# A change to a kernel

A Trainium2 kernel in Tile for eight cores. Each change is traced through the code before it is run; then its result is given, and at the end why.

## The inputs

From the reference program:

~~~python
kernel_name = 'mk_macaron_d1_jaxref_r2_1cf9a4'
~~~

The reference program's inputs, by name, type and shape, before any split over the cores:

~~~text
L0_attn_x: bfloat16 [4, 2048, 512]
L0_attn_ln_w: bfloat16 [512]
L0_attn_ln_b: bfloat16 [512]
L0_attn_W_in: bfloat16 [2048, 512]
L0_attn_W_conv: bfloat16 [1024, 4]
L0_attn_b_conv: bfloat16 [1024]
L0_attn_W_xproj: bfloat16 [64, 1024]
L0_attn_W_dt: bfloat16 [1024, 32]
L0_attn_b_dt: bfloat16 [1024]
L0_attn_A_log: bfloat16 [1024, 16]
L0_attn_D_skip: bfloat16 [1024]
L0_attn_W_out: bfloat16 [512, 1024]
L0_ffn_W_r: bfloat16 [512, 512]
L0_ffn_W_k: bfloat16 [512, 512]
L0_ffn_W_v: bfloat16 [512, 512]
L0_ffn_mu_r: bfloat16 [512]
L0_ffn_mu_k: bfloat16 [512]
~~~

## The kernel

This version passes the check below.

~~~python
import numpy as np
import concourse.bass as bass
from concourse import mybir
from concourse.libnrt import (
    PhysicalAddress,
    get_dma_mask_from_physical,
    logical_to_physical_core_id,
)
BF = mybir.dt.bfloat16
F32 = mybir.dt.float32
ALU = mybir.AluOpType
ACT = mybir.ActivationFunctionType
POOL = mybir.EngineType.Pool
SP = mybir.EngineType.SP
P = 128
L = 2048
D = 512
TS = [512, 512, 512, 512]
NCH = len(TS)
OFF = [sum(TS[:c]) for c in range(NCH)]
TM = max(TS)
HM = TM // 2
N = 16
EPS = 1e-5
GRP = 4
NG = N // GRP
def input_shard_spec():
    b = ("core_a", "core_b")
    return {
        "L0_attn_x": (b, None, None),
        "L0_attn_W_conv": ("hbm", None),
        "L0_attn_b_conv": ("hbm",),
        "L0_attn_W_xproj": (None, "hbm"),
        "L0_attn_W_dt": ("hbm", None),
        "L0_attn_b_dt": ("hbm",),
        "L0_attn_A_log": ("hbm", None),
        "L0_attn_D_skip": ("hbm",),
    }
def _narrow(mask, n):
    out = 0
    for i in range(16):
        if mask >> i & 1 and n:
            out |= 1 << i
            n -= 1
    return out
def _phys(logical):
    return logical_to_physical_core_id(logical)
class Arm:
    def __init__(self, arm):
        self.arm = arm
        self.rank = arm.logical % 8
        self.base = arm.logical - self.rank
        self.h = self.rank % 2
        self.b = self.rank // 2
    def phys(self, rank):
        return PhysicalAddress.from_phys(_phys(self.base + rank), node_id=self.arm.node_id_4)
    def mask(self, src, dst, n):
        s, d = _phys(self.base + src), _phys(self.base + dst)
        if s == d:
            return _narrow(0xFFFF, n)
        return _narrow(get_dma_mask_from_physical(s, d), n)
    def dst(self, rank, n):
        pa = self.phys(rank)
        return dict(pid=pa.pnc, routing_id=pa.rid, dma_engine_mask=self.mask(self.rank, rank, n))
def kernel(tc, ins, outs):
    nc = tc.nc
    from contextlib import ExitStack
    with ExitStack() as st:
        K(tc, nc, ins, outs, st).run()
DG = (P + 1) * GRP
NE = 8
AHEAD_A = 5
AHEAD_X = 3
BUDGET = 1300
LAG = 6
class K:
    def __init__(self, tc, nc, ins, outs, st):
        self.tc, self.nc, self.ins, self.out, self.st = tc, nc, ins, outs[0], st
        self.x1r, self.fr, self.xts = {}, {}, {}
        self.used = 0
    def run(self):
        tc, nc, st = self.tc, self.nc, self.st
        self.W = st.enter_context(tc.tile_pool(name="w", bufs=1))
        self.S = st.enter_context(tc.tile_pool(name="s", bufs=2))
        self.PS = st.enter_context(tc.tile_pool(name="ps", bufs=2, space=bass.MemoryType.PSUM))
        self.DR = st.enter_context(tc.tile_pool(name="dr", bufs=2, space=bass.MemoryType.DRAM))
        W = self.W
        self.xn_all = [W.tile([P, 2, 4 * HM], BF, name=f"xn_all{c}") for c in range(2)]
        self.dbl_in = [W.tile([P, TM // P, 64], F32, name=f"dbl_in{c}") for c in range(3)]
        self.y_all = [W.tile([P, 2, 4 * HM], BF, name=f"y_all{c}") for c in range(2)]
        self.halo_in = [W.tile([P, 4], BF, name=f"halo_in{c}") for c in range(NCH + 1)]
        self.obuf = self.DR.tile([8, NCH, P, HM // P, D], BF, name="obuf", bufs=1)
        nc.gpsimd.memset(self.halo_in[0][:], 0.0)
        shared = [t[:] for t in self.xn_all + self.dbl_in + self.y_all + self.halo_in]
        shared.append(self.obuf[:])
        with tc.collective(replica_groups=[list(range(8))], shared_outs=shared, sems=5 * NCH + 2) as cc:
            self.cc = cc
            with tc.manual_schedule():
                self.body()
    def sem(self, kind, c):
        return self.cc.sems["xdyho".index(kind) * NCH + c]
    def late_sem(self, kind):
        return self.cc.sems[5 * NCH + "yo".index(kind)]
    def wk(self, shape, dtype, name="wk"):
        return self.PS.tile(shape, dtype, name=name, tag="wk", bufs=3)
    def setup(self):
        nc, W, S, ins = self.nc, self.W, self.S, self.ins
        pid = nc.sync.partition_id()
        h = pid % 2
        self.h = h
        self.load_x(0)
        x = ins["L0_attn_x"]
        hx = S.tile([P, D], BF, name="hx", tag="th_b", bufs=2)
        nc.sync.dma_start(out=hx[0:1, :], in_=x[0][TS[0] // 2 - 1:TS[0] // 2, :])
        hy = S.tile([P, D], BF, name="hy", tag="u", bufs=2)
        def nat(src, shape, eng):
            t = S.tile(shape, BF, name="nat", tag="hh", bufs=4)
            eng.dma_start(out=t[:], in_=src)
            return t
        def sq(key):
            return ins[key][:].rearrange("(j p) c -> p j c", p=P)
        def raw(name, key, n, eng):
            t = W.tile([P, n], BF, name=name + "_b")
            eng.dma_start(out=t[:], in_=ins[key][:].rearrange("(k p) -> p k", p=P))
            return t
        muk_b = raw("muk", "L0_ffn_mu_k", 4, nc.scalar)
        mur_b = raw("mur", "L0_ffn_mu_r", 4, nc.scalar)
        natk = nat(sq("L0_ffn_W_k"), [P, 4, D], nc.scalar)
        natr = nat(sq("L0_ffn_W_r"), [P, 4, D], nc.sync)
        tab = np.zeros((8, P, 1), np.float32)
        for r in range(8):
            tab[r, :, 0] = r % 2
        tab = nc.inline_tensor(tab, name="half_masks")
        hm = W.tile([P, 1], F32, name="hm")
        nc.sync.dma_start(out=hm[:], in_=tab[bass.ds(pid, 1)].squeeze(0))
        natv = nat(sq("L0_ffn_W_v"), [P, 4, D], nc.sync)
        def src_in(z):
            return ins["L0_attn_W_in"][bass.ds(h * D + z * 2 * D, D), :].rearrange("(j p) c -> p j c", p=P)
        nat0 = nat(src_in(0), [P, 4, D], nc.sync)
        for c in range(1, NCH):
            nc.sync.dma_start(out=hy[c - 1:c, :], in_=x[0][bass.ds(h * (TS[c] // 2) + OFF[c] - 1, 1), :])
        ident32 = S.tile([P, P], F32, name="ident32", bufs=1, tag="x2")
        nc.gpsimd.memset(ident32[:], 0.0)
        nc.gpsimd.affine_select(out=ident32[:], in_=ident32[:], compare_op=ALU.not_equal, fill=1.0,
                                base=0, pattern=[[-1, P]], channel_multiplier=1)
        self.ident = W.tile([P, P], BF, name="ident")
        nc.gpsimd.tensor_copy(self.ident[:], ident32[:])
        self.state = W.tile([P, 4, N], F32, name="state")
        nc.gpsimd.memset(self.state[:], 0.0)
        self.mhalf = W.tile([P, 2], F32, name="mhalf")
        nc.gpsimd.memset(self.mhalf[:], -0.5)
        self.junk = W.tile([P, 1], F32, name="junk")
        self.carry = W.tile([P, 4, 3], BF, name="carry")
        nc.gpsimd.memset(self.carry[:], 0.0)
        def f32(src, n, name):
            t = W.tile([P, n], F32, name=name)
            nc.vector.tensor_copy(t[:], src[:])
            return t
        def one_minus(src, name):
            t = W.tile([P, 4], F32, name=name)
            nc.vector.tensor_scalar(out=t[:], in0=src[:], scalar1=-1.0, scalar2=1.0, op0=ALU.mult, op1=ALU.add)
            return t
        muk = f32(muk_b, 4, "muk")
        muk1 = one_minus(muk, "muk1")
        mur = f32(mur_b, 4, "mur")
        mur1 = one_minus(mur, "mur1")
        self.nev = 0
        xt = self.xts[0]
        nb = TS[0] // 2 // P
        norms = [self.norm(xt[:, i, :], "_f", fast=True) for i in range(nb)] + [self.norm(hx[0:1, :], "_b", 1, True)]
        for _ in range(2):
            got = [next(g) for g in norms]
        lnw_b = raw("lnw", "L0_attn_ln_w", 4, nc.gpsimd)
        lnb_b = raw("lnb", "L0_attn_ln_b", 4, nc.gpsimd)
        wcb = W.tile([P, 4, 4], BF, name="wcb")
        nc.gpsimd.dma_start(out=wcb[:], in_=ins["L0_attn_W_conv"][:].rearrange("(k p) j -> p k j", p=P))
        bconv_b = raw("bconv", "L0_attn_b_conv", 4, nc.gpsimd)
        natx = S.tile([P, D], BF, name="natx", tag="u", bufs=2)
        nc.gpsimd.dma_start(out=natx[0:64, :], in_=ins["L0_attn_W_xproj"][:])
        natd = W.tile([P, 4, 32], BF, name="natd")
        nc.gpsimd.dma_start(out=natd[:], in_=ins["L0_attn_W_dt"][:].rearrange("(k p) r -> p k r", p=P))
        alb = W.tile([P, 4, N], BF, name="alb")
        nc.gpsimd.dma_start(out=alb[:], in_=ins["L0_attn_A_log"][:].rearrange("(k p) n -> p k n", p=P))
        bdt_b = raw("bdt", "L0_attn_b_dt", 4, nc.gpsimd)
        dsk_b = raw("dsk", "L0_attn_D_skip", 4, nc.gpsimd)
        def evac(out, in_, scale=None, eng=None):
            self.nev += 1
            e = eng or ("a" if self.nev % 2 else "v")
            if e == "a":
                if scale is None:
                    nc.scalar.copy(out=out, in_=in_)
                else:
                    nc.scalar.activation(out, in_, ACT.Identity, scale=scale)
            else:
                if scale is None:
                    nc.vector.tensor_copy(out, in_)
                else:
                    nc.vector.tensor_scalar(out=out, in0=in_, scalar1=scale, scalar2=None, op0=ALU.mult)
        def transpose_in(natt, emit):
            for k in range(4):
                ps = self.wk([P, 4 * P], BF)
                for j in range(4):
                    nc.tensor.transpose(out=ps[:, j * P:(j + 1) * P], in_=natt[:, j, k * P:(k + 1) * P],
                                        identity=self.ident[:])
                emit(k, ps)
        self.wrm, self.wrp, self.wkm, self.wkp, self.wv = (
            W.tile([P, 4, D], BF, name=n) for n in ("wrm", "wrp", "wkm", "wkp", "wv"))
        def two(dm, dp, m, m1):
            def emit(k, ps):
                evac(dm[:, k, :], ps[:], m[:, k:k + 1], "a")
                evac(dp[:, k, :], ps[:], m1[:, k:k + 1], "v")
            return emit
        transpose_in(natk, two(self.wkm, self.wkp, muk, muk1))
        got = [next(g) for g in norms]
        self.xb0, xb8 = got[:nb], got[nb]
        self.halo = W.tile([P, 4, NCH], BF, name="halo")
        def to_halo(xb, n, c):
            ps = self.wk([P, 4, 8], BF)
            for k in range(4):
                nc.tensor.transpose(out=ps[:, k, 0:n], in_=xb[:, k * P:(k + 1) * P], identity=self.ident[:n, :n])
            nc.vector.tensor_copy(self.halo[:, :, c:c + n], ps[:, :, 0:n])
        to_halo(xb8, 1, 0)
        nc.vector.tensor_scalar(out=self.halo[:, :, 0], in0=self.halo[:, :, 0], scalar1=hm[:, 0:1], scalar2=None,
                                op0=ALU.mult)
        self.xnT0 = S.tile([P, 4, HM + 1], BF, name="xnT", tag="xnT_f", bufs=1)
        nc.scalar.copy(out=self.xnT0[:, :, 0:1], in_=self.halo[:, :, 0:1])
        for i in range(nb):
            self.to_channels(self.xb0[i], i, self.xnT0[:, :, 1:])
        nat1 = nat(src_in(1), [P, 4, D], nc.sync)
        transpose_in(natr, two(self.wrm, self.wrp, mur, mur1))
        self.win = W.tile([P, 4, 2, D], BF, name="win")
        self.bin = W.tile([P, 2, 4], F32, name="bin")
        def rest():
            for k in range(4):
                ps = self.wk([P, 4 * P], BF)
                for j in range(4):
                    nc.tensor.transpose(out=ps[:, j * P:(j + 1) * P], in_=natv[:, j, k * P:(k + 1) * P],
                                        identity=self.ident[:])
                evac(self.wv[:, k, :], ps[:], 0.25)
                if k % 2:
                    yield
            lnw = f32(lnw_b, 4, "lnw")
            yield from self.norm_rows(hy, to_halo)
            while not self.ffn_done:
                yield
            yield from project(0, nat0, lnw)
            self.A = W.tile([P, 4, N], F32, name="A")
            nc.scalar.activation(self.A[:], alb[:], ACT.Exp)
            while not self.sent:
                yield
            yield from project(1, nat1, lnw, False)
            yield from rest_of()
        def project(z, natt, lnw, wait=True):
            bps = self.PS.tile([P, 4], F32, name="bps", tag="yp", bufs=1)
            for k in range(4):
                ps = self.wk([P, 4 * P], BF)
                for j in range(4):
                    nc.tensor.transpose(out=ps[:, j * P:(j + 1) * P], in_=natt[:, j, k * P:(k + 1) * P],
                                        identity=self.ident[:])
                raw_t = S.tile([P, D], BF, name="raww", tag="th_b", bufs=2)
                nc.vector.tensor_copy(raw_t[:], ps[:])
                nc.scalar.activation(self.win[:, k, z, :], ps[:], ACT.Identity, scale=lnw[:, k:k + 1])
                def bias(k=k, raw_t=raw_t, bps=bps, z=z):
                    for j in range(4):
                        nc.tensor.matmul(bps[:, j:j + 1], raw_t[:, j * P:(j + 1) * P], lnb_b[:, k:k + 1],
                                         start=(k == 0 and j == 0), stop=(k == 3), skip_group_check=True)
                    if k == 3:
                        nc.vector.tensor_copy(self.bin[:, z, :], bps[:])
                if wait:
                    yield
                bias()
        def rest_of():
            wc = f32(wcb[:].rearrange("p k j -> p (k j)"), 16, "wc")
            self.bconv = f32(bconv_b, 4, "bconv")
            self.convd = W.tile([P, 4, 4, P], BF, name="convd")
            for k in range(4):
                for j in range(4):
                    nc.vector.tensor_scalar(out=self.convd[:, k, j, :], in0=self.ident[:],
                                            scalar1=wc[:, 4 * k + j:4 * k + j + 1],
                                            scalar2=1.0, op0=ALU.mult, op1=ALU.mult)
            self.wx = W.tile([P, 4, 64], BF, name="wx")
            ps = self.wk([P, 4, 64], BF)
            for k in range(4):
                nc.tensor.transpose(out=ps[:, k, :], in_=natx[0:64, k * P:(k + 1) * P], identity=self.ident[:64, :64])
            nc.vector.tensor_copy(self.wx[:], ps[:])
            self.wdt = W.tile([32, 4, P], BF, name="wdt")
            ps = self.wk([32, 4, P], BF)
            for k in range(4):
                nc.tensor.transpose(out=ps[:, k, :], in_=natd[:, k, :], identity=self.ident[:])
            nc.vector.tensor_copy(self.wdt[:], ps[:])
            self.warm(8)
            nc.vector.tensor_scalar(out=self.A[:], in0=self.A[:], scalar1=-1.0, scalar2=None, op0=ALU.mult)
            self.bdt = f32(bdt_b, 4, "bdt")
            dsk = f32(dsk_b, 4, "dsk")
            self.dskd = W.tile([P, 4, P], BF, name="dskd")
            for k in range(4):
                nc.vector.tensor_scalar(out=self.dskd[:, k, :], in0=self.ident[:], scalar1=dsk[:, k:k + 1],
                                        scalar2=1.0, op0=ALU.mult, op1=ALU.mult)
            yield
        self.sent = self.ffn_done = self.swapped = False
        return rest()
    def norm_rows(self, hy, to_halo):
        for xb in self.norm(hy[0:NCH - 1, :], "_b", NCH - 1, True):
            yield
        to_halo(xb, NCH - 1, 1)
    def preload(self, func):
        self.nc.scalar.activation(self.junk[:], self.mhalf[:, 0:1], func)
    def late(self):
        nc, W, S = self.nc, self.W, self.S
        self.wout = W.tile([P, 2, 4, D], BF, name="wout")
        ts = []
        for o in range(2):
            off = self.h * D if o == 0 else (1 - self.h) * D
            t = S.tile([P, 4, D], BF, name="nat", tag=("y", "x2")[o], bufs=1)
            nc.sync.dma_start(out=t[:], in_=self.ins["L0_attn_W_out"][:, bass.ds(off, D)].rearrange(
                "(j p) c -> p j c", p=P))
            ts.append(t)
        zero = S.tile([P, DG], BF, name="zero", tag="th_b", bufs=2)
        nc.gpsimd.memset(zero[:], 0.0)
        self.dz = [self.DR.tile([NG * TM // P, P * DG], BF, name=f"dz{i}", bufs=1) for i in range(2)]
        for i in (1, 0):
            nc.sync.dma_start(out=self.dz[i][:].rearrange("r (t s) -> t r s", s=DG),
                              in_=zero[:].unsqueeze(1).to_broadcast([P, NG * TM // P, DG]))
        for _ in range(4):
            yield
        for o in range(2):
            for k in range(4):
                ps = self.wk([P, D], BF)
                for j in range(4):
                    nc.tensor.transpose(out=ps[:, j * P:(j + 1) * P], in_=ts[o][:, j, k * P:(k + 1) * P],
                                        identity=self.ident[:])
                nc.scalar.copy(out=self.wout[:, o, k, :], in_=ps[:])
                yield
    def load_x(self, c):
        nc, H = self.nc, TS[c] // 2
        xt = self.S.tile([P, HM // P, D], BF, name="xt", tag="xt", bufs=1)
        src = self.ins["L0_attn_x"][0][bass.ds(self.h * H + OFF[c], H), :].rearrange("(i p) d -> p i d", p=P)
        nc.sync.dma_start(out=xt[:, 0:H // P, :], in_=src)
        self.xts[c] = xt
    def mm(self, out, lhsT, rhs, **kw):
        self.used += rhs.free_size() if hasattr(rhs, "free_size") else int(np.prod(rhs.shape[1:]))
        self.nc.tensor.matmul(out, lhsT, rhs, **kw)
    def tp(self, **kw):
        self.used += P
        self.nc.tensor.transpose(**kw)
    def stats(self, a, who, p=P):
        nc = self.nc
        bs = self.S.tile([P, 6], F32, name="bs", tag="bs" + who, bufs=2)
        mv = self.S.tile([P, 2], F32, name="mv", tag="mv" + who, bufs=3)
        nc.vector.bn_stats(out=bs[:p, :], in_=a)
        nc.vector.bn_aggr(out=mv[:p, :], in_=bs[:p, :])
        return mv
    def norm(self, a, who, p=P, fast=False):
        nc = self.nc
        mv = self.stats(a, who, p)
        r = self.S.tile([P, 3], F32, name="rr", tag="rr" + who, bufs=2)
        eng = nc.vector if fast else nc.gpsimd
        yield
        eng.tensor_scalar(out=r[:p, 1:2], in0=mv[:p, 1:2], scalar1=EPS, scalar2=1.0, op0=ALU.add, op1=ALU.mult)
        nc.gpsimd.tensor_tensor(out=r[:p, 0:1], in0=r[:p, 1:2], in1=self.mhalf[:p, 0:1], op=ALU.pow)
        xb = self.S.tile([P, D], BF, name="xb", tag="xb" + who, bufs=2)
        if not fast:
            eng.tensor_scalar(out=r[:p, 2:3], in0=r[:p, 0:1], scalar1=mv[:p, 0:1], scalar2=-1.0,
                              op0=ALU.mult, op1=ALU.mult)
        yield
        if fast:
            nc.vector.tensor_scalar(out=xb[:p, :], in0=a, scalar1=mv[:p, 0:1], scalar2=r[:p, 0:1],
                                    op0=ALU.subtract, op1=ALU.mult)
        else:
            nc.scalar.activation(xb[:p, :], a, ACT.Identity, scale=r[:p, 0:1], bias=r[:p, 2:3])
        yield xb[:p, :]
    def to_channels(self, src, i, dst):
        nc = self.nc
        ps = self.wk([P, 4, P], BF)
        for k in range(4):
            self.tp(out=ps[:, k, :], in_=src[:, k * P:(k + 1) * P], identity=self.ident[:])
        nc.scalar.copy(out=dst[:, :, i * P:(i + 1) * P], in_=ps[:])
    def ffn(self, xnT, H, fast, emit, who):
        nc, S = self.nc, self.S
        nb, mg = H // P, 512 // H
        ka = S.tile([P, 4, HM], BF, name="ka", tag="ka" + who, bufs=1)
        krs = []
        def square(m, kr):
            eng = nc.vector if fast else nc.gpsimd
            eng.tensor_tensor(out=ka[:, m:m + mg, :H], in0=kr, in1=kr, op=ALU.mult)
        for m2 in range(0, 4, mg):
            ps = self.wk([P, mg, H], F32)
            for mi in range(mg):
                m = m2 + mi
                for k in range(4):
                    self.mm(ps[:, mi, :], self.wkm[:, k, m * P:(m + 1) * P], xnT[:, k, 1:H + 1],
                                     start=(k == 0), stop=False)
                for k in range(4):
                    self.mm(ps[:, mi, :], self.wkp[:, k, m * P:(m + 1) * P], xnT[:, k, 0:H],
                                     start=False, stop=(k == 3))
                if mi % (mg // 2) == mg // 2 - 1 and mi < mg - 1:
                    yield "hold"
            kr = S.tile([P, mg * H], BF, name="kr", tag="kr" + who, bufs=1)
            kr = kr[:].rearrange("p (m t) -> p m t", m=mg)
            nc.scalar.activation(kr, ps[:], ACT.Relu)
            yield
            square(m2, kr)
        ths = []
        for i in range(nb):
            ps = self.wk([P, D], F32)
            for k in range(4):
                self.mm(ps[:], xnT[:, k, 1 + i * P:1 + (i + 1) * P], self.wrm[:, k, :],
                                 start=(k == 0), stop=False)
            yield "hold"
            for k in range(4):
                self.mm(ps[:], xnT[:, k, i * P:(i + 1) * P], self.wrp[:, k, :], start=False, stop=(k == 3))
            th = S.tile([P, D], BF, name="th", tag="th" + who, bufs=2)
            nc.scalar.activation(th[:], ps[:], ACT.Tanh, scale=0.5)
            ths.append(th)
            yield
        def block(i):
            ps = self.wk([P, D], F32)
            for k in range(4):
                self.mm(ps[:], ka[:, k, i * P:(i + 1) * P], self.wv[:, k, :], start=(k == 0), stop=(k == 3))
            yield "hold"
            if not fast:
                for _ in range(4):
                    yield "hold"
            g = S.tile([P, D], F32, name="g", tag="g" + who, bufs=2 if who == "_f" else 1)
            nc.vector.scalar_tensor_tensor(out=g[:], in0=ths[i][:], scalar=1.0, in1=ps[:], op0=ALU.add, op1=ALU.mult)
            yield
            yield from emit(i, g)
        self.ffn_done = True
        yield from self.stagger([block(i) for i in range(nb)], 1 if fast else 3)
    def stagger(self, gens, gap):
        live, step = [], 0
        while gens or live:
            if gens and step % gap == 0:
                live.append(gens.pop(0))
            said = []
            for g in list(live):
                w = next(g, "end")
                if w == "end":
                    live.remove(g)
                else:
                    said.append(w)
            if said or gens:
                yield "hold" if "hold" in said else None
            step += 1
    def front(self, c, fast=False):
        nc, S, tc, cc = self.nc, self.S, self.tc, self.cc
        T = TS[c]
        H, nb, nt = T // 2, T // 2 // P, T // P
        eng = nc.vector if fast else nc.gpsimd
        xt = self.xts[c]
        def start(i):
            norm = self.norm(xt[:, i, :], "_f")
            next(norm)
            yield
            next(norm)
            for _ in range(5):
                yield
            xb = next(norm)
            yield
            self.to_channels(xb, i, xnT[:, :, 1:])
            yield
        if c == 0:
            xnT = self.xnT0
        else:
            xnT = S.tile([P, 4, HM + 1], BF, name="xnT", tag="xnT_f", bufs=1)
            nc.scalar.copy(out=xnT[:, :, 0:1], in_=self.halo[:, :, c:c + 1])
            yield from self.stagger([start(i) for i in range(nb)], 1)
        x1r = S.tile([P, HM // P, D], BF, name="x1r", tag="x1r", bufs=3)
        self.x1r[c] = x1r
        xs_flat = S.tile([P, 4 * HM], BF, name="xs_own", tag="xs_own", bufs=1)[:, :4 * H]
        xs_own = xs_flat.rearrange("p (k t) -> p k t", k=4)
        def emit(i, g):
            eng.tensor_tensor(out=g[:], in0=g[:], in1=xt[:, i, :], op=ALU.add)
            if not fast:
                for _ in range(4):
                    yield
            mv = self.stats(g[:], "_f")
            yield
            sc = S.tile([P, 8], F32, name="sc", tag="sc", bufs=2)
            xb = S.tile([P, D], BF, name="xb", tag="xb_f", bufs=2)
            ts, pool = eng.tensor_scalar, nc.gpsimd
            def power(o, i_):
                pool.tensor_tensor(out=sc[:, o:o + 1], in0=sc[:, i_:i_ + 1], in1=self.mhalf[:, 0:1], op=ALU.pow)
            ts(out=sc[:, 6:7], in0=mv[:, 1:2], scalar1=EPS, scalar2=1.0, op0=ALU.add, op1=ALU.mult)
            power(0, 6)
            if fast:
                yield
            ts(out=sc[:, 1:2], in0=mv[:, 1:2], scalar1=sc[:, 0:1], scalar2=sc[:, 0:1], op0=ALU.mult, op1=ALU.mult)
            ts(out=sc[:, 7:8], in0=sc[:, 1:2], scalar1=EPS, scalar2=1.0, op0=ALU.add, op1=ALU.mult)
            power(2, 7)
            if fast:
                yield
            eng.tensor_tensor(out=sc[:, 3:4], in0=sc[:, 0:1], in1=sc[:, 2:3], op=ALU.mult)
            if fast:
                nc.vector.tensor_scalar(out=xb[:], in0=g[:], scalar1=mv[:, 0:1], scalar2=sc[:, 3:4],
                                        op0=ALU.subtract, op1=ALU.mult)
            else:
                ts(out=sc[:, 6:7], in0=sc[:, 3:4], scalar1=mv[:, 0:1], scalar2=-1.0, op0=ALU.mult, op1=ALU.mult)
            pool.tensor_scalar(out=sc[:, 4:5], in0=sc[:, 0:1], scalar1=1.0, scalar2=1.0, op0=ALU.add, op1=ALU.mult)
            pool.tensor_scalar(out=sc[:, 5:6], in0=sc[:, 0:1], scalar1=mv[:, 0:1], scalar2=-1.0,
                               op0=ALU.mult, op1=ALU.mult)
            if not fast:
                for _ in range(5):
                    yield
                nc.scalar.activation(xb[:], g[:], ACT.Identity, scale=sc[:, 3:4], bias=sc[:, 6:7])
            yield
            self.to_channels(xb, i, xs_own)
            nc.scalar.activation(x1r[:, i, :], g[:], ACT.Identity, scale=sc[:, 4:5], bias=sc[:, 5:6])
            yield
        yield from self.ffn(xnT, H, fast, emit, "_f")
        if c + 1 < NCH:
            self.load_x(c + 1)
        yield
        xf = self.xn_all[c % 2][:, :, :4 * H]
        xa = xf.rearrange("p f (k t) -> p f k t", k=4)
        for arm in tc.SwitchCoreId([POOL], n=128):
            a = Arm(arm)
            for r in (a.rank ^ 1, a.rank):
                cc.remote_dma(xf[:, a.h], xs_flat, remote_sem=self.sem("x", c), **a.dst(r, NE))
        cc.wait_inc(self.sem("x", c), 2 * NE, acquire=[xf])
        if fast:
            self.preload(ACT.Silu)
            self.sent = True
        for _ in range(5):
            yield
        xs = S.tile([P, 4, TM + 3], BF, name="xs", tag="xs", bufs=1)
        xc, zs, de, uT = [], [], [], []
        nc.scalar.copy(out=xs[:, :, 0:3], in_=self.carry[:])
        for m in range(4):
            ps = self.wk([P, 2, H], F32)
            for k in range(4):
                self.mm(ps[:], self.win[:, k, 0, m * P:(m + 1) * P], xa[:, :, k, :],
                                 start=(k == 0), stop=(k == 3))
            nc.scalar.activation(xs[:, m, 3:3 + T].rearrange("p (f t) -> p f t", f=2), ps[:], ACT.Identity,
                                 bias=self.bin[:, 0, m:m + 1])
            yield
        nc.scalar.copy(out=self.carry[:], in_=xs[:, :, T:T + 3])
        def batch(mm, act):
            pss = []
            yield "want"
            for m in range(4):
                if m == 3:
                    yield "lock"
                    act(0, pss[0])
                ps = self.wk([P, T], F32)
                mm(m, ps)
                pss.append(ps)
                if m < 2:
                    yield "lock"
            for m in range(1, 4):
                act(m, pss[m])
            yield
        def conv(m, ps):
            for j in range(4):
                self.mm(ps[:], self.convd[:, m, j, :], xs[:, m, j:j + T], start=(j == 0), stop=(j == 3))
        def silu_x(m, ps):
            t = S.tile([P, TM], BF, name="xc", tag="xc", bufs=6)
            nc.scalar.activation(t[:, :T], ps[:], ACT.Silu, bias=self.bconv[:, m:m + 1])
            xc.append(t[:, :T])
        yield from batch(conv, silu_x)
        ps = self.wk([P, nt, 64], F32)
        for tb in range(nt):
            for k in range(4):
                self.mm(ps[:, tb, :], xc[k][:, tb * P:(tb + 1) * P], self.wx[:, k, :],
                                 start=(k == 0), stop=(k == 3))
        mine = S.tile([P, TM // P, 64], F32, name="mine", tag="u", bufs=2)[:, :nt]
        nc.scalar.copy(out=mine, in_=ps[:])
        yield
        yield
        di = self.dbl_in[c % 3][:, :nt]
        for arm in tc.SwitchCoreId([POOL], n=128):
            a = Arm(arm)
            cc.remote_dma(di, mine, remote_sem=self.sem("d", c), **a.dst(a.rank ^ 1, NE))
        cc.wait_inc(self.sem("d", c), NE, acquire=[di])
        def zin(m, ps):
            for k in range(4):
                self.mm(ps[:].rearrange("p (f t) -> p f t", f=2), self.win[:, k, 1, m * P:(m + 1) * P],
                                 xa[:, :, k, :], start=(k == 0), stop=(k == 3))
        def silu_z(m, ps):
            t = S.tile([P, TM], BF, name="zs", tag="zs", bufs=6)
            nc.scalar.activation(t[:, :T], ps[:], ACT.Silu, bias=self.bin[:, 1, m:m + 1])
            zs.append(t[:, :T])
        if fast:
            self.preload(ACT.Softplus)
        else:
            yield from batch(zin, silu_z)
        yield
        dbl = S.tile([P, TM // P, 64], BF, name="dbl", tag="dbl", bufs=2)
        nc.vector.tensor_tensor(out=dbl[:, :nt], in0=mine, in1=di, op=ALU.add)
        yield
        ps = self.wk([64, nt, P], BF)
        for tb in range(nt):
            self.tp(out=ps[:, tb, :], in_=dbl[:, tb, :], identity=self.ident[:])
        dT = S.tile([P, TM], BF, name="dT", tag="kr_f", bufs=1)[0:64]
        nc.scalar.copy(out=dT[:, :T], in_=ps[:].rearrange("r b t -> r (b t)"))
        cd = self.DR.tile([N, TM], BF, name="cd", bufs=2)
        nc.sync.dma_start(out=cd[:, :T], in_=dT[48:64, :T])
        bd, cr = [], []
        if c > 0:
            dz = self.dz[c % 2]
            for tb in range(nt):
                nc.sync.dma_start(out=dz[:].rearrange("(g b) (t s) -> t b g s", g=NG, s=DG)[:, tb, :, 0:GRP],
                                  in_=dbl[:, tb, 32:48].rearrange("p (g n) -> p g n", n=GRP))
        def bc(g):
            t = S.tile([P, TM * GRP], BF, name="bd", tag="bd", bufs=5)
            if c == 0:
                t = t[:].rearrange("p (b n t) -> p b n t", n=GRP, t=P)
                for tb in range(nt):
                    nc.gpsimd.affine_select(
                        out=t[:, tb],
                        in_=dbl[:, tb, 32 + g * GRP:32 + (g + 1) * GRP].unsqueeze(2).to_broadcast([P, GRP, P]),
                        pattern=[[0, GRP], [-1, P]], compare_op=ALU.is_equal, fill=0.0, base=0, channel_multiplier=1)
                t = t.rearrange("p b n t -> p b t n")
            else:
                nb4 = TM // P
                t = t[:].rearrange("p (b t n) -> p b t n", n=GRP, t=P)
                nc.sync.dma_start(out=t[:, :nt].rearrange("p b t n -> p b (t n)"),
                                  in_=dz[g * nb4:g * nb4 + nt, 0:P * P * GRP].rearrange("b (t f) -> t b f", t=P))
            bd.append(t)
            t = S.tile([P, GRP, TM], BF, name="cr", tag="cr", bufs=5)
            nc.sync.dma_start(out=t[:, :, :T], in_=cd[g * GRP:(g + 1) * GRP, :T].partition_broadcast(P))
            cr.append(t)
        self.fr[c] = (xc, zs, de, uT, bd, cr, bc)
        for g in range(NG if fast else 1):
            bc(g)
        yield
        def dtp(m, ps):
            self.mm(ps[:], self.wdt[:, m, :], dT[0:32, :T], start=True, stop=True)
        def softplus(m, ps):
            t = S.tile([P, TM], BF, name="de", tag="de", bufs=6)
            nc.scalar.activation(t[:, :T], ps[:], ACT.Softplus, bias=self.bdt[:, m:m + 1])
            de.append(t[:, :T])
        if fast:
            ps = self.wk([P, T], F32)
            dtp(0, ps)
            softplus(0, ps)
            self.preload(ACT.Exp)
        else:
            yield from batch(dtp, softplus)
        def turn(m):
            if not fast and m == 0:
                for _ in range(4):
                    yield
            u = S.tile([P, TM], BF, name="u", tag="u", bufs=2)[:, :T]
            nc.vector.tensor_tensor(out=u, in0=de[m], in1=xc[m], op=ALU.mult)
            yield
            if not fast:
                yield
            ps = self.wk([P, nt, P], BF)
            for tb in range(nt):
                self.tp(out=ps[:, tb, :], in_=u[:, tb * P:(tb + 1) * P], identity=self.ident[:])
            t = S.tile([P, TM // P, P], BF, name="uT", tag="uT", bufs=6)
            if fast and m == 0:
                nc.vector.tensor_copy(t[:, :nt], ps[:])
            else:
                nc.scalar.copy(out=t[:, :nt], in_=ps[:])
            uT.append(t)
            yield
        def later():
            yield "want"
            pss = []
            for m in range(1, 4):
                pss.append(self.wk([P, T], F32))
                dtp(m, pss[-1])
            for m in range(1, 4):
                softplus(m, pss[m - 1])
            yield
            yield from self.stagger([turn(m) for m in range(1, 4)], 1)
            yield from batch(zin, silu_z)
        if fast:
            yield from turn(0)
            self.later = later
        else:
            yield from self.stagger([turn(m) for m in range(4)], 1)
    def scan(self):
        nc, S, tc, cc = self.nc, self.S, self.tc, self.cc
        its = [(c, m, n) for c in range(NCH) for m in range(4) for n in range(N)]
        dA, px, hh, accs, yps, ys = {}, {}, {}, [], {}, {}
        fronts, backs = [], [self.later(), self.late()]
        s0 = {}
        def entry(c, m):
            de = self.fr[c][2][m]
            d0 = S.tile([P, 1 + N], F32, name="d0", tag="d0", bufs=2)
            nc.scalar.copy(out=d0[:, 0:1], in_=de[:, 0:1])
            nc.scalar.activation(d0[:, 1:], self.A[:, m, :], ACT.Exp, scale=d0[:, 0:1])
            t = S.tile([P, N], BF, name="s0", tag="s0", bufs=2)
            nc.gpsimd.tensor_tensor(out=t[:], in0=d0[:, 1:], in1=self.state[:, m, :], op=ALU.mult)
            s0[c, m] = t
        def ex(g):
            c, m, n = its[g]
            t = S.tile([P, TM], F32, name="dA", tag="dA", bufs=AHEAD_A + 1)[:, :TS[c]]
            nc.scalar.activation(t, self.fr[c][2][m], ACT.Exp, scale=self.A[:, m, n:n + 1])
            dA[g] = t
        def dbx(g):
            c, m, n = its[g]
            uT, bd = self.fr[c][3:5]
            t = self.PS.tile([P, TM], F32, name="px", tag="px", bufs=4)[:, :TS[c]]
            nt = TS[c] // P
            few = sum(recent[-2:])
            for tb in [0] * (0 if few >= 1024 else 1 if few >= 512 else 2) + list(range(nt)):
                nc.tensor.matmul(t[:, tb * P:(tb + 1) * P], uT[m][:, tb, :], bd[n // GRP][:, tb, :, n % GRP],
                                 start=True, stop=True)
                if tb == nt - 1 and c and m:
                    nc.tensor.matmul(t[:, 0:1], self.ident[:], s0[c, m][:, n:n + 1], start=False, stop=True,
                                     skip_group_check=True)
            px[g] = t
        def acc(g):
            c, m, n = its[g]
            xc, zs = self.fr[c][0:2]
            if n == 0:
                yps[c, m] = self.PS.tile([P, TM], F32, name="yp", tag="yp", bufs=1)[:, :TS[c]]
                nc.tensor.matmul(yps[c, m], self.dskd[:, m, :], xc[m], start=True, stop=False)
            nc.tensor.matmul(yps[c, m], self.ident[:], hh[g][:, n % GRP, :], start=False, stop=(n == N - 1))
        def gate(c, m):
            H = TS[c] // 2
            if m == 0:
                ys[c] = S.tile([P, 2, 4 * HM], BF, name="y", tag="y", bufs=1)[:, :, :4 * H]
            nc.vector.tensor_tensor(out=ys[c][:, :, m * H:(m + 1) * H], in0=yps[c, m].rearrange("p (f t) -> p f t", f=2),
                                    in1=self.fr[c][1][m].rearrange("p (f t) -> p f t", f=2), op=ALU.mult)
        def swap(c, k0=0, k1=4):
            H = TS[c] // 2
            ya, y = self.y_all[c % 2][:, :, k0 * H:k1 * H], ys[c][:, :, k0 * H:k1 * H]
            sem = self.late_sem("y") if k0 else self.sem("y", c)
            for arm in tc.SwitchCoreId([POOL], n=128):
                a = Arm(arm)
                cc.remote_dma(ya[:, 1], y[:, 1 - a.h], remote_sem=sem, **a.dst(a.rank ^ 1, NE))
                cc.remote_dma(ya[:, 0], y[:, a.h], remote_sem=sem, **a.dst(a.rank, NE))
            cc.wait_inc(sem, 2 * NE, acquire=[ya])
        said = {id(fronts): None, id(backs): None}
        def run(gens):
            other = backs if gens is fronts else fronts
            if said[id(other)] == "lock":
                return False
            if said[id(gens)] == "want" and said[id(other)] == "hold":
                return False
            while gens:
                said[id(gens)] = next(gens[0], "end")
                if said[id(gens)] != "end":
                    return True
                gens.pop(0)
            said[id(gens)] = None
            return False
        def flush(gens):
            other = backs if gens is fronts else fronts
            while gens:
                if not run(gens) and gens:
                    run(other)
        tasks = []
        def due(g, f):
            tasks.append((g, f))
        def do_tasks(g):
            while True:
                ready = [t for t in tasks if t[0] <= g]
                if not ready:
                    return
                t = min(ready, key=lambda t: t[0])
                tasks.remove(t)
                t[1]()
        total, credit = len(its), 0
        recent = [0, 0]
        for g in range(AHEAD_A):
            ex(g)
        for g in range(AHEAD_X):
            dbx(g)
        for g in range(total):
            c, m, n = its[g]
            i = g % (4 * N)
            if i == 0 and c + 1 < NCH:
                fronts.append(self.front(c + 1))
            if i == 4 * N - AHEAD_A - 1:
                print("DBG", c, [getattr(b,"__name__",0) for b in backs])
                flush(fronts)
            if c and n == 4 and m < 3:
                entry(c, m + 1)
            if g + AHEAD_A < total:
                ex(g + AHEAD_A)
            if g + AHEAD_X < total:
                dbx(g + AHEAD_X)
            if n % GRP == 0:
                hh[g] = S.tile([P, GRP * TM], BF, name="hh", tag="hh", bufs=4)[:, :GRP * TS[c]].rearrange(
                    "p (j t) -> p j t", j=GRP)
            else:
                hh[g] = hh[g - 1]
            nc.vector.tensor_tensor_scan(out=hh[g][:, n % GRP, :], data0=dA.pop(g), data1=px.pop(g),
                                         initial=self.state[:, m, n:n + 1] if c and m == 0 else 0.0, op0=ALU.mult, op1=ALU.add)
            if n % GRP == GRP - 1:
                q = n // GRP
                if c + 1 < NCH:
                    nc.gpsimd.tensor_copy(self.state[:, m, q * GRP:(q + 1) * GRP], hh[g][:, :, TS[c] - 1])
                eng = nc.vector if g >= total - 9 else nc.gpsimd
                eng.tensor_tensor(out=hh[g], in0=hh[g], in1=self.fr[c][5][q][:, :, :TS[c]], op=ALU.mult)
                for j in range(GRP):
                    due(g + LAG + (j if q else 3 + j // 2), lambda k=g - GRP + 1 + j: acc(k))
                if m == 3 and q and c + 1 < NCH:
                    due(max(g + 1, g - i + 4 * N - AHEAD_A), lambda c=c, q=q: self.fr[c + 1][6](q))
                if n == N - 1:
                    due(g + LAG + GRP + 1, lambda c=c, m=m: gate(c, m))
                    if c == NCH - 1 and m == 2:
                        def send(c=c):
                            flush(backs)
                            swap(c, 0, 3)
                            backs.append(self.wait(4 * N))
                            backs.append(self.back(c, True))
                        due(g + LAG + GRP + 3, send)
                    elif c == NCH - 1 and m == 3:
                        def send(c=c):
                            swap(c, 3, 4)
                            self.swapped = True
                        due(g + LAG + GRP + 3, send)
                    elif m == 3:
                        def send(c=c):
                            swap(c)
                            backs.append(self.wait(4))
                            backs.append(self.back(c))
                        due(g + LAG + GRP + 3, send)
            do_tasks(g)
            credit = min(credit + BUDGET, BUDGET)
            def step(gens):
                before = self.used
                run(gens)
                return self.used - before
            self.used = 0
            if c < NCH - 1:
                run(fronts)
                more = i % 2 == 0 and i < 24 or i % 8 == 7
                if more:
                    run(fronts)
                if not more or g < 24:
                    run(backs)
            else:
                for _ in range(2):
                    if credit > 0:
                        credit -= step(backs)
            recent.append(self.used)
        do_tasks(1 << 30)
        flush(backs)
    def wait(self, n):
        for _ in range(n):
            yield
    def back(self, c, fast=False):
        nc, S, tc, cc = self.nc, self.S, self.tc, self.cc
        T = TS[c]
        H, nb = T // 2, T // 2 // P
        eng = nc.vector if fast else nc.gpsimd
        ya = self.y_all[c % 2][:, :, :4 * H].rearrange("p o (k t) -> p o k t", k=4)
        x1r = self.x1r.pop(c)
        xnT = S.tile([P, 4, HM + 1], BF, name="xnT", tag="xnT_b", bufs=1)
        x2 = S.tile([P, HM // P, D], F32, name="x2", tag="x2", bufs=1)
        def halo():
            last = S.tile([P, 4], BF, name="last", tag="last", bufs=2)
            nc.scalar.copy(out=last[:], in_=xnT[:, :, H])
            if not fast:
                yield
            for arm in tc.SwitchCoreId([POOL], n=128):
                a = Arm(arm)
                to = c if a.h == 0 else c + 1
                if to < NCH:
                    cc.remote_dma(self.halo_in[to][:], last[:], remote_sem=self.sem("h", to), **a.dst(a.rank ^ 1, 4))
        def project(ps, i, ks, stop):
            for o in range(2):
                for k in ks:
                    self.mm(ps[:], ya[:, o, k, i * P:(i + 1) * P], self.wout[:, o, k, :],
                                     start=False, stop=stop and o == 1 and k == ks[-1])
                if o == 0 and len(ks) > 1:
                    yield "hold"
        def start(i):
            ps = self.wk([P, D], F32)
            self.mm(ps[:], self.ident[:], x1r[:, i, :], start=True, stop=False)
            if fast:
                yield from project(ps, i, range(3), False)
                while not self.swapped:
                    yield "hold"
                if i == nb - 1:
                    self.warm(10)
                yield from project(ps, i, [3], True)
                norm = self.norm(ps[:], "_b", fast=True)
                next(norm)
                nc.scalar.copy(out=x2[:, i, :], in_=ps[:])
                yield "hold"
                next(norm)
                yield "hold"
                xb = next(norm)
                yield
                self.to_channels(xb, i, xnT[:, :, 1:])
                if i == nb - 1:
                    yield from halo()
                yield
                return
            else:
                yield from project(ps, i, range(4), True)
                yield "hold"
                xb = S.tile([P, D], BF, name="xb", tag="xb_b", bufs=2)
                sm = S.tile([P, 6], F32, name="sm", tag="rr_b", bufs=2)
                ts = nc.gpsimd.tensor_scalar
                nc.scalar.activation(x2[:, i, :], ps[:], ACT.Identity, accum_out=sm[:, 0:1])
                ts(out=sm[:, 1:2], in0=sm[:, 0:1], scalar1=-1.0 / D, scalar2=1.0, op0=ALU.mult, op1=ALU.mult)
                for _ in range(4):
                    yield
                nc.scalar.activation(xb[:], x2[:, i, :], ACT.Square, bias=sm[:, 1:2], accum_out=sm[:, 2:3])
                ts(out=sm[:, 3:4], in0=sm[:, 2:3], scalar1=1.0 / D, scalar2=EPS, op0=ALU.mult, op1=ALU.add)
                nc.gpsimd.tensor_tensor(out=sm[:, 4:5], in0=sm[:, 3:4], in1=self.mhalf[:, 0:1], op=ALU.pow)
                nc.gpsimd.tensor_tensor(out=sm[:, 5:6], in0=sm[:, 4:5], in1=sm[:, 1:2], op=ALU.mult)
                for _ in range(5):
                    yield
                nc.scalar.activation(xb[:], x2[:, i, :], ACT.Identity, scale=sm[:, 4:5], bias=sm[:, 5:6])
                yield
            self.to_channels(xb, i, xnT[:, :, 1:])
            yield
        yield from self.stagger([start(i) for i in (range(nb)[::-1] if fast else range(nb))], 1 if fast else 2)
        if not fast:
            yield from halo()
            yield
        hi = self.halo_in[c]
        for arm in tc.SwitchCoreId([POOL], n=128):
            a = Arm(arm)
            if a.h == 1 or c > 0:
                cc.wait_inc(self.sem("h", c), 4, acquire=[hi[:]])
        if not fast:
            for _ in range(4):
                yield
        nc.scalar.copy(out=xnT[:, :, 0], in_=hi[:])
        ot = S.tile([P, HM // P, D], BF, name="ot", tag="ot", bufs=1)
        ob = self.obuf
        def send(i0, i1, sem):
            for arm in tc.SwitchCoreId([POOL], n=128):
                a = Arm(arm)
                cc.remote_dma(ob[a.rank, c][:, i0:i1], ot[:, i0:i1], remote_sem=sem, **a.dst(0, NE))
        def store(i0, i1, sem):
            for arm in tc.SwitchCoreId([POOL, SP], n=128):
                a = Arm(arm)
                if a.rank == 0:
                    cc.wait_inc(sem, 8 * NE, acquire=[ob[:, c, :, i0:i1]])
                    for h in range(2):
                        for i in range(i0, i1):
                            t0 = OFF[c] + h * H + i * P
                            nc.sync.dma_start(out=self.out[:, t0:t0 + P, :],
                                              in_=ob[:, c, :, i, :].rearrange("(b h) p d -> h b p d", h=2)[h])
        def emit(i, g):
            eng.tensor_tensor(out=ot[:, i, :], in0=g[:], in1=x2[:, i, :], op=ALU.add)
            if fast:
                send(i, i + 1, self.late_sem("o") if i else self.sem("o", c))
            yield
        yield from self.ffn(xnT, H, fast, emit, "_b")
        yield
        if fast:
            for i in range(nb):
                store(i, i + 1, self.late_sem("o") if i else self.sem("o", c))
            return
        send(0, nb, self.sem("o", c))
        for _ in range(6):
            yield
        store(0, nb, self.sem("o", c))
        yield
    def warm(self, n):
        ps = self.wk([P, D], F32)
        for _ in range(n):
            self.nc.tensor.matmul(ps[:], self.ident[:], self.win[:, 0, 0, :], start=True, stop=True)
    def body(self):
        rest = self.setup()
        for _ in self.front(0, True):
            next(rest, None)
        self.scan()
~~~

## The check

Each version is built for the chip and then run in the instruction-level simulator with its race detector on. The run must end, and the outputs must be finite and agree with the reference within bounds. A version can fail by a data race, a semaphore race, a deadlock, NaN or inf, wrong values, a read of memory that it has not written, or a refusal by the build. The simulator fills memory that was never written with NaN and refuses most reads of bytes that still belong to an earlier tile. Tile gives a tile its slot at its first write; tiles of one tag take their slots in the order in which the code first writes them, while other ready work may be reordered; a deadlock over slots is found when the kernel is built. The race detector takes semaphore waits and drains, with what follows from them, as order. Queue order serves between TensorE's matmuls and transposes, except in the row-tile case below; on another engine it does not order a compute instruction's write after an earlier compute instruction's read, whatever the distance. It also counts as data races, when nothing orders them, two engines on one PSUM bank and 32-partition quadrant, reads included; two matmuls from different row tiles of one tiling mode into one bank and quadrant; and two Pool instructions in which different Q7 cores both read or both write the same 16 partitions, the cores being counted from each operand's start partition. A wait on an engine's compute instruction covers its earlier compute instructions. Most reads of SBUF or PSUM bytes last written under another tensor's name are refused, padding included.

## Change 1, to the kernel above

~~~diff
--- before.py
+++ after.py
@@ -500,7 +500,7 @@
             pool.tensor_scalar(out=sc[:, 5:6], in0=sc[:, 0:1], scalar1=mv[:, 0:1], scalar2=-1.0,
                                op0=ALU.mult, op1=ALU.mult)
             if not fast:
-                for _ in range(5):
+                for _ in range(7):
                     yield
                 nc.scalar.activation(xb[:], g[:], ACT.Identity, scale=sc[:, 3:4], bias=sc[:, 6:7])
             yield
@@ -822,11 +822,12 @@
             self.used = 0
             if c < NCH - 1:
                 run(fronts)
-                more = i % 2 == 0 and i < 24 or i % 8 == 7
-                if more:
+                if i % 2 == 0 and i < 32 or i % 4 == 3:
                     run(fronts)
-                if not more or g < 24:
+                if i < 32 or i % 2 == 0:
                     run(backs)
+                if not fronts and not getattr(self,"dbg",0)==c+1:
+                    print("DBGF",c,i); self.dbg=c+1
             else:
                 for _ in range(2):
                     if credit > 0:
~~~

### Trace

1. Hunks in order.
   - `emit` in `front`: the non-fast wait before the `xb` activation goes from 5 to 7 yields. It touches tags `sc`, `xb_f`, `g_f` only in time.
   - Pacing in `scan`: `run(fronts)` runs twice when `i % 2 == 0 and i < 32 or i % 4 == 3`. `run(backs)` runs when `i < 32 or i % 2 == 0`. This moves every front/back instruction against the scan, and so the tags `wk`, `xc`, `zs`, `de`, `uT`, `y`.
   - A print and `self.dbg`: host-side only, no instruction.

2. Are `sc`, `xb_f` and `g_f` outrun by the two extra yields? Two blocks are live, three steps apart, and each of these tags has two slots. Closed.

3. Front steps (one per `run`), counted for front(2) during c=1, H=256.
   - The two `start` generators have 8 yields each, offset 1: F1–F9.
   - `ffn`: F10–F13 for `ka`, F14–F17 for `th`.
   - A block yields 1+4+1, then `emit` 4+1+7+1+1, in all 20. Two blocks offset 3 take 23 steps: F18–F40.
   - F41 is `load_x`, F42–F46 the x exchange, F47–F50 `xs`.
   - conv batch: "want" F51, "lock" F52–F54, activations F55. Then F56 and F57.
   - zin batch: "want" F58, "lock" F59–F61. F62 issues activations m=0 (before the last matmul has its tile) through m=3. In fact `act(0, pss[0])`, the fourth matmul and acts 1–3 all come at F62.

4. c=0, does `later`/`late` stay in time for tag `y`? `later` has 11 steps, and the y-tagged tile's transposes are steps 16–19 of backs. B7 says "want" at i=6. F14 and F16 leave "hold" at i=7 and i=8, so B8 comes at i=9, B11 at i=12 and B19 at i=20. `gate(0,0)` first writes `y` at g=15+LAG+GRP+1=26. `uT[1]` appears at i=3 and is needed by `dbx(16)` at g=13. Closed.

5. c=1, the pace of fronts. Each four iterations give 7 steps while i<32, so i=27 ends at F49. Then i=28: F51; 29: F52; 30: F54; 31: F56; 32: F57; 33: F58; 34: F59; 35: F61; 36: F62.

   Does `back(0)` hold this up? `swap(0)` is due at g=63+13=76, i=12. `wait(4)` covers i=12–15 and `back` starts at i=16. Up to i=36 its "hold" steps are 0–3, i=16–19. At F51 and F58 the last word of backs is None, so neither "want" is refused. `back` never says "lock". F62 is therefore issued at i=36.

6. `xc` (6 slots): the m=3 tile at F55, i=31, needs `xc[1]` of the current chunk. Its last reader is the `dskd` matmul in `acc` for local g=16, due 19+6+3=28. Already issued. Closed.

7. `zs`: `tag="zs", bufs=6`. Front(2) brings four tiles while chunk 1 holds four. m=0 and m=1 take chunk 0's old slots, m=2 needs `gate(1,0)` (i=26, issued), m=3 needs the release of chunk 1's `zs[1]`. The only reader of that is `gate(1,1)`, due 31+6+4+1=42. F62 is issued at i=36, six iterations earlier. Can the scan still reach the gate?

8. ScalarE. The Trainium skill's PSUM page gives ScalarE and VectorE strict FIFO queues, and the body is under `tc.manual_schedule()`, so the code order stands. At iteration 36 the last exponential issued is `ex(g + AHEAD_A)`, local 41. The `silu_z` for m=3 follows. `ex` of local 42 is issued at iteration 37, behind it.

9. VectorE. In iteration 42 `tensor_tensor_scan` is issued before `do_tasks(g)`, so scan 42 stands ahead of `gate(1,1)`. Scan 42 reads `dA.pop(g)`, written by the exponential of local 42. The ring: `silu_z` m=3 waits for the slot held until `gate(1,1)`; the gate stands behind scan 42; scan 42 waits for its exponential; that exponential stands behind `silu_z` m=3.

10. Was this ring open before? With doubles only at i%8==7 after 24 and two fewer steps, the zin activations came beyond i=42. At c=0 the new F62 falls at i=41, with exponentials to 46 already issued, so no ring closes there. The first ring is at c=1.

11. The remaining places, briefly. The changed pace of backs shifts `wk` use; at c=1 the front's two-tile hold (F21–F22, about i=11–12) precedes `back`'s first hold at i=16, so three slots likely suffice. The print lines read `fronts`, `c`, `i` and `self.dbg` only.

12. Forecast: the slot ring on `zs` is fixed by code order and does not depend on timing, and it should be found as a deadlock when the kernel is built. The remaining doubt is whether the builder may lift `ex` or the gate over a blocked instruction under the manual schedule.

Verdict before the run: it deadlocks (chance of passing: 12 in 100).

### Result

The version deadlocked.

~~~text
concourse.bass_interp.DeadlockException: Deadlock detected!
Tile zs_4108 (needed by I-4109, InstActivation from kernel.py::581) is waiting for a slot of tag 'zs' (without tag= or offset=, a tile's tag is its name) of pool 's' (bufs=6); all of that tag's slots are held by zs_2381, zs_2383, zs_2385, zs_4097, zs_4104, zs_4106.
If the tiles on a line above must be live at the same time, raise bufs= for their tag or give some of them another tag.
Core 0, ins I-4111, InstTensorCopy from kernel.py::852 deadlocked waiting for instruction I-4109, InstActivation from kernel.py::581 to start in instruction I-4111
Core 0, ins I-4113, InstActivation from kernel.py::692 deadlocked waiting for instruction I-4111, InstTensorCopy from kernel.py::852 to start in instruction I-4113
Core 0, ins I-4123, InstActivation from kernel.py::692 deadlocked waiting for instruction I-4113, InstActivation from kernel.py::692 to start in instruction I-4123
Core 0, ins I-4134, BassTileSwitchBlock from kernel.py::855 deadlocked waiting for instruction I-4111, InstTensorCopy from kernel.py::852 to complete in instruction I-4134
Core 0, ins I-4264, InstActivation from kernel.py::692 deadlocked waiting for instruction I-4123, InstActivation from kernel.py::692 to start in instruction I-4264
Core 0, ins I-4274, InstTensorCopy from kernel.py::789 deadlocked waiting for instruction I-4134, BassTileSwitchBlock from kernel.py::855 to start in instruction I-4274
Core 0, ins I-4275, InstTensorTensor from kernel.py::791 deadlocked waiting for instruction I-4274, InstTensorCopy from kernel.py::789 to complete in instruction I-4275
Core 0, ins I-4283, InstTensorCopy from kernel.py::595 deadlocked waiting for instruction I-4264, InstActivation from kernel.py::692 to start in instruction I-4283
Core 0, ins I-4285, InstDMACopy from kernel.py::597 deadlocked waiting for instruction I-4283, InstTensorCopy from kernel.py::595 to complete in instruction I-4285
Core 0, ins I-4286, InstDMACopy from kernel.py::602 dead
~~~

## Trying a fix

Steps 7 to 9 found it. `zs_4108` is the m=3 tile; `zs_2381` is chunk 1's `zs[1]`, held until `gate(1,1)` at 42. I-4113 at line 692 is local exponential 42, queued behind I-4109 and I-4111. The z batch must follow that gate.

~~~diff
--- before.py
+++ after.py
@@ -78,4 +78,5 @@
         self.tc, self.nc, self.ins, self.out, self.st = tc, nc, ins, outs[0], st
         self.x1r, self.fr, self.xts = {}, {}, {}
+        self.gated = (0, -1)
         self.used = 0
     def run(self):
@@ -584,4 +585,6 @@
             self.preload(ACT.Softplus)
         else:
+            while self.gated < (c - 1, 1):
+                yield
             yield from batch(zin, silu_z)
         yield
@@ -713,4 +716,5 @@
             nc.tensor.matmul(yps[c, m], self.ident[:], hh[g][:, n % GRP, :], start=False, stop=(n == N - 1))
         def gate(c, m):
+            self.gated = (c, m)
             H = TS[c] // 2
             if m == 0:
~~~

The z batch now starts at iteration 42, after `gate(c-1,1)`, so its fourth tile finds a released slot. Its activations come at 45, and the front ends about 58, before the flush at 59. No memory is added, where a seventh slot costs 1024 bytes per partition. The risk is `wk`: back(0) runs on into chunk 2, where the recount reaches three held tiles but never four. Chance of passing: 82 in 100.

The patched version passed the check.

The run confirms that holding the z batch back cures the slot ring; the patched version was not run on a chip. It confirms neither the 45 and 58 of the forecast nor its count for `wk`. The forecast's flush at 59 is wrong: `i == 4 * N - AHEAD_A - 1` is 58, and that flush finishes whatever is left of the front. The wait holds all four z tiles, though only the fourth takes the slot that `gate(c-1, 1)` releases, so iterations 33 to 41 at c=1 lose front work. It is also stricter than this ring needs: with the fourth activation issued from i=37 on, exponential 42 is already ahead of it. `xc` still relies on pace: due at 28, wanted at 31.

## Why change 1 failed

The deciding rule is the message's own: under `tc.manual_schedule()` an instruction waits for the earlier one on its queue "to start". In the original kernel the activation step was the 60th. It fell at i=42 for c=1, where `do_tasks(g)` issues the gate before the front runs. That order put the activations behind the gate, but it was not the only margin: this ring closes only when they are issued by i=36, because iteration 37 issues exponential 42 before the front runs.

On a chip. The build stops while the instructions are being ordered, so no program exists and nothing reaches a chip.

The trace in hindsight. The forecast of the trace was right, by the real cause; steps 7 to 9 decided it. Recounting gives step 62 at i=36 for c=1, as written.

Step 10 is false in "the zin activations came beyond i=42". In the passing kernel they fall at exactly i=42 for c=1, in the same iteration as the gate and after it.

Step 12's doubt is settled for `ex`, which the builder did not lift over the blocked instructions. The gate itself is not in the printed part of the message. The patched version passes with the longer wait in `emit` and the faster pace kept, so neither is a fault once the z batch follows the gate.

To carry over. When a pacing change moves a producer earlier under a manual schedule, count the iteration at which it takes each shared slot and compare it with the iteration that issues the slot's last reader. If the producer comes first, check whether anything that reader queues behind needs work queued after the producer.
